# A change to a kernel

A Trainium2 kernel in Tile. Each change is traced through the code before it is run; then its result is given, and at the end why.

## The reference

~~~python
import numpy as np
import jax
import jax.numpy as jnp
def _softmax(x, axis=-1):
    return jax.nn.softmax(x, axis=axis)
def _gelu(x):
    return jax.nn.gelu(x, approximate=True)
def _silu(x):
    return jax.nn.silu(x)
def _sigmoid(x):
    return jax.nn.sigmoid(x)
def _layernorm(x, axis=-1, eps=1e-05):
    m = jnp.mean(x, axis=axis, keepdims=True)
    v = jnp.var(x, axis=axis, keepdims=True)
    return (x - m) / jnp.sqrt(v + eps)
def _scatter_add(tgt, idx, src, axis=0):
    return tgt.at[idx].add(src)
def _segment_sum(src, seg, n):
    return jax.ops.segment_sum(src, seg, n)
kernel_name = 'mk_seq_preln_d1_jaxref_r8_56d71a'
def setup_inputs(seed: int=0):
    np.random.seed(seed)
    _w = jnp.asarray
    def _L0_attn_setup():
        import math
        import jax, jax.numpy as jnp
        import numpy as np
        B, T, H = (2, 256, 128)
        NH, WINDOW = (16, 32)
        HD = H // NH
        key = jax.random.key(seed)
        ks = jax.random.split(key, 4)
        x = jax.random.normal(ks[0], (B, T, H), dtype=jnp.float32)
        W_qkv = jax.random.normal(ks[1], (H, 3 * H), dtype=jnp.float32) * (1.0 / math.sqrt(H))
        b_qkv = jnp.zeros((3 * H,), dtype=jnp.float32)
        W_out = jax.random.normal(ks[2], (H, H), dtype=jnp.float32) * (1.0 / math.sqrt(H))
        b_out = jnp.zeros((H,), dtype=jnp.float32)
        return {'x': x, 'W_qkv': W_qkv, 'b_qkv': b_qkv, 'W_out': W_out, 'b_out': b_out}
    _L0_attn_in = _L0_attn_setup()
    def _L0_ffn_setup():
        import jax, jax.numpy as jnp
        import numpy as np
        DIM = 128
        HID = 512
        E = 8
        TOPK = 2
        ALPHA = 2.0
        B, T = (1, 256)
        DOWN_SCALE = 0.01
        key = jax.random.key(seed)
        ks = jax.random.split(key, 8)
        s = 1.0 / np.sqrt(DIM)
        sh = 1.0 / np.sqrt(HID)
        return {'x': jax.random.normal(ks[0], (B, T, DIM), jnp.float32), 'w_router': jax.random.uniform(ks[1], (DIM, E), jnp.float32, -s, s), 'w_up': jax.random.uniform(ks[2], (E - 1, DIM, HID), jnp.float32, -s, s), 'w_gate': jax.random.uniform(ks[3], (E - 1, DIM, HID), jnp.float32, -s, s), 'w_down': jax.random.normal(ks[4], (E - 1, HID, DIM), jnp.float32) * DOWN_SCALE, 'ws_up': jax.random.uniform(ks[5], (DIM, HID), jnp.float32, -s, s), 'ws_gate': jax.random.uniform(ks[6], (DIM, HID), jnp.float32, -s, s), 'ws_down': jax.random.normal(ks[7], (HID, DIM), jnp.float32) * DOWN_SCALE}
    _L0_ffn_in = _L0_ffn_setup()
    _d = {'L0_attn_x': _L0_attn_in['x'], 'L0_attn_W_qkv': _L0_attn_in['W_qkv'], 'L0_attn_b_qkv': _L0_attn_in['b_qkv'], 'L0_attn_W_out': _L0_attn_in['W_out'], 'L0_attn_b_out': _L0_attn_in['b_out'], 'L0_ffn_w_router': _L0_ffn_in['w_router'], 'L0_ffn_w_up': _L0_ffn_in['w_up'], 'L0_ffn_w_gate': _L0_ffn_in['w_gate'], 'L0_ffn_w_down': _L0_ffn_in['w_down'], 'L0_ffn_ws_up': _L0_ffn_in['ws_up'], 'L0_ffn_ws_gate': _L0_ffn_in['ws_gate'], 'L0_ffn_ws_down': _L0_ffn_in['ws_down']}
    _x0 = _d['L0_attn_x']
    _d['L0_attn_x'] = jax.random.normal(jax.random.fold_in(jax.random.key(seed), 1), (8, 512, 128), dtype=_x0.dtype)
    del _x0
    return _d
def reference(L0_attn_x, L0_attn_W_qkv, L0_attn_b_qkv, L0_attn_W_out, L0_attn_b_out, L0_ffn_w_router, L0_ffn_w_up, L0_ffn_w_gate, L0_ffn_w_down, L0_ffn_ws_up, L0_ffn_ws_gate, L0_ffn_ws_down):
    def _L0_attn_ref(x, W_qkv, b_qkv, W_out, b_out):
        import math
        import jax, jax.numpy as jnp
        import numpy as np
        B, T, H = (2, 256, 128)
        NH, WINDOW = (16, 32)
        HD = H // NH
        b, t, h = x.shape
        qkv = x @ W_qkv + b_qkv
        qkv = qkv.reshape(b, t, 3, NH, HD)
        qkv = jnp.transpose(qkv, (2, 0, 3, 1, 4))
        q, k, v = (qkv[0], qkv[1], qkv[2])
        scores = jnp.einsum('bnid,bnjd->bnij', q, k) / math.sqrt(HD)
        idx = jnp.arange(t)
        diff = idx[:, None] - idx[None, :]
        mask = (diff < 0) | (diff >= WINDOW)
        scores = jnp.where(mask[None, None], -jnp.inf, scores)
        attn = jax.nn.softmax(scores, axis=-1)
        out = jnp.einsum('bnij,bnjd->bnid', attn, v)
        out = jnp.transpose(out, (0, 2, 1, 3)).reshape(b, t, h)
        return out @ W_out + b_out
    def _L0_ffn_ref(x, w_router, w_up, w_gate, w_down, ws_up, ws_gate, ws_down):
        import jax, jax.numpy as jnp
        import numpy as np
        DIM = 128
        HID = 512
        E = 8
        TOPK = 2
        ALPHA = 2.0
        B, T = (1, 256)
        DOWN_SCALE = 0.01
        logits = x @ w_router
        probs = jax.nn.softmax(logits.astype(jnp.float32), axis=-1).astype(logits.dtype)
        topk_vals, topk_idx = jax.lax.top_k(probs, TOPK)
        up = jnp.einsum('btd,edh->ebth', x, w_up)
        gate = jax.nn.silu(jnp.einsum('btd,edh->ebth', x, w_gate))
        exp_out = jnp.einsum('ebth,ehd->ebtd', up * gate, w_down)
        out = jnp.zeros_like(x)
        eids = jnp.arange(E - 1)
        for i in range(TOPK - 1):
            idx_i = topk_idx[..., i]
            sel = (idx_i[None, :, :] == eids[:, None, None]).astype(x.dtype)
            gathered = jnp.einsum('ebt,ebtd->btd', sel, exp_out)
            out = out + ALPHA * topk_vals[..., i:i + 1] * gathered
        shared = x @ ws_up * jax.nn.silu(x @ ws_gate) @ ws_down
        return out + shared
    x = L0_attn_x
    x = x + _L0_attn_ref(_layernorm(x, axis=-1), L0_attn_W_qkv, L0_attn_b_qkv, L0_attn_W_out, L0_attn_b_out)
    x = x + _L0_ffn_ref(_layernorm(x, axis=-1), L0_ffn_w_router, L0_ffn_w_up, L0_ffn_w_gate, L0_ffn_w_down, L0_ffn_ws_up, L0_ffn_ws_gate, L0_ffn_ws_down)
    return x
_drawn_inputs = setup_inputs
def setup_inputs(seed=0):
    import zlib
    import numpy as np
    out = dict(_drawn_inputs(seed))
    spreads = {'L0_attn_b_qkv': (0.0, 0.1), 'L0_attn_b_out': (0.0, 0.1)}
    factors = {'L0_ffn_w_router': 3.015,
     'L0_ffn_w_up': 2.869,
     'L0_ffn_w_gate': 2.977,
     'L0_ffn_w_down': 2.875}
    for name, (base, spread) in spreads.items():
        noise = np.random.default_rng([zlib.crc32(name.encode()), seed]).standard_normal(out[name].shape)
        drawn = base * np.exp(spread * noise) if base else spread * noise
        out[name] = jnp.asarray(drawn.astype(out[name].dtype))
    for name, factor in factors.items():
        out[name] = (out[name] * factor).astype(out[name].dtype)
    return out
~~~

## The kernel

This version passes the check below. Parts that the changes do not touch are left out, as marked.

~~~python
import math
from contextlib import ExitStack
import concourse.bass as bass
import concourse.tile as tile
from concourse import mybir
from concourse.bass import ds
from concourse.masks import make_identity
from concourse._compat import with_exitstack
F32 = mybir.dt.float32
F32R = mybir.dt.float32r
BF16 = mybir.dt.bfloat16
I32 = mybir.dt.int32
AF = mybir.ActivationFunctionType
ALU = mybir.AluOpType
AX = mybir.AxisListType
PSUM = bass.MemoryType.PSUM
DRAM = bass.MemoryType.DRAM
P = 128
NEG = -1.0e30
WARM = (10, 4, 6)
FILL = (0, 1, 1, 1, 1, 1, 1, 0, 2, 0, 1, 1, 0)
def attention(ctx, tc, ps, x, wpk_d, x2a, rows, x2nT, lg, ident, late_setup, filler, man):
    nc = tc.nc
    B, T, D = x.shape
    TH = 256
    HB = T // TH
    NT2 = TH // P
    NQ = TH // 32
    NH = B * HB
    NU = NH * 4
    KC = TH + 32
    SC = 1.0 / math.sqrt(8.0)
    with ExitStack() as c:
        w1 = c.enter_context(tc.tile_pool(name="a_w1", bufs=1))
        w2 = c.enter_context(tc.tile_pool(name="a_w2", bufs=2))
        w3 = c.enter_context(tc.tile_pool(name="a_w3", bufs=3))
        dp = c.enter_context(tc.tile_pool(name="a_dp", bufs=3, space=DRAM))
        dp1 = c.enter_context(tc.tile_pool(name="a_dp1", bufs=1, space=DRAM))
        st = {}
        nhalf = w1.tile([P, NT2], F32, name="nhalf")
        wpk = w1.tile([P, wpk_d.shape[1]], F32, name="wpk")
# ... lines 42 to 44 left out
        qb_t = [w1.tile([P, 2, 4, 4, TH], BF16, name=f"qbd{i}") for i in range(2)]
        kb_t = [w1.tile([P, 2, 4, KC], BF16, name=f"kb{i}") for i in range(2)]
        vs_t = [w1.tile([P, NT2, 288], F32, name=f"vs{i}") for i in range(2)]
        v2_t = [w1.tile([P, NQ * 144 + 56], F32, name=f"v2{i}") for i in range(2)]
        vd_t = [dp1.tile([T + 32, 288], F32, name=f"vd{i}") for i in range(3)]
        mk = w1.tile([P, 96], BF16, name="mk")
        def xslice(H):
            return x2a[:, NT2 * H : NT2 * H + NT2, :]
        def load_x(H):
            b, hf = divmod(H, HB)
            nc.sync.dma_start(xslice(H), x[b, TH * hf : TH * hf + TH].rearrange("(t p) d -> p t d", p=P))
        def ln_stats(src, H, tag, fast=False):
            st_ = w2.tile([P, NT2, 6], F32, tag=f"st{tag}", name=f"st{tag}_{H}")
            mv = w2.tile([P, NT2, 2], F32, tag=f"mv{tag}", name=f"mv{tag}_{H}")
            ve = w2.tile([P, NT2], F32, tag=f"ve{tag}", name=f"ve{tag}_{H}")
            rs = w2.tile([P, NT2], F32, tag=f"rs{tag}", name=f"rs{tag}_{H}")
            for t in range(NT2):
                nc.vector.bn_stats(st_[:, t, :], src[:, t])
            for t in range(NT2):
                nc.vector.bn_aggr(mv[:, t, :], st_[:, t, :])
            (nc.vector if fast else nc.gpsimd).tensor_scalar(ve, mv[:, :, 1], 1e-5, None, op0=ALU.add)
            nc.gpsimd.tensor_tensor(rs, ve, nhalf, op=ALU.pow)
            st["ln", tag, H] = mv, rs
        def ln_norm(src, dst, H, tag):
            mv, rs = st.pop(("ln", tag, H))
            for t in range(NT2):
                if t % 2 == 0 or H < 3:
                    nc.vector.tensor_scalar(
                        dst[:, t], src[:, t], mv[:, t, 0:1], rs[:, t : t + 1], op0=ALU.subtract, op1=ALU.mult
                    )
                    continue
                nm = w2.tile([P, 1], F32, tag=f"nm{tag}", name=f"nm{tag}_{H}")
                nc.vector.scalar_tensor_tensor(nm, mv[:, t, 0:1], -1.0, rs[:, t : t + 1], op0=ALU.mult, op1=ALU.mult)
                nc.scalar.activation(dst[:, t], src[:, t], AF.Identity, bias=nm, scale=rs[:, t : t + 1])
        def prep_n(H):
            xn = w2.tile([P, NT2, D], F32, tag="xn", name=f"xn{H}")
            ln_norm(xslice(H), xn, H, "a")
            st["xn", H] = xn
        def prep_b(H):
            xn = st.pop(("xn", H))
            pt = ps.tile([P, 512], F32, tag="m", bufs=2, name=f"pxT{H}")
            for t in range(NT2):
                nc.tensor.transpose(pt[:, P * t : P * t + P], xn[:, t], ident)
            xT = w2.tile([P, TH], F32, tag="xT", name=f"xT{H}")
            nc.scalar.copy(xT, pt[:, :TH])
            st["xT", H] = xT
            st["qk", H] = w2.tile([P, 2, 4, TH], BF16, tag="qk", name=f"qk{H}")
            st["d", H, 0] = dp.tile([2, P, 3, TH], BF16, tag="qd", name=f"qd{H}")
            if H % HB == 0:
                st["kd", H // HB] = dp.tile([2, P, 3, T], BF16, tag="kd", name=f"kd{H}")
            st["d", H, 1] = st["kd", H // HB][:, :, :, TH * (H % HB) : TH * (H % HB) + TH]
        def prep_c(H, w):
            pq = ps.tile([P, 512], F32, tag="m", bufs=2, name=f"pq{H}_{w}")[:, :TH]
            nc.tensor.matmul(pq, wqkv[:, P * w : P * w + P], st["xT", H], start=True, stop=True)
            p3 = st["qk", H][:, w]
            hi = p3[:, 2 * w]
            rm = w2.tile([P, TH], F32, tag="rm", name=f"rm{H}_{w}")
            ro = rm
            if w == 0:
                hi, ro, pq = (
                    hi.rearrange("p (q n) -> p n q", q=32),
                    rm.rearrange("p (q n) -> p n q", q=32),
                    pq.rearrange("p (n q) -> p n q", q=32),
                )
            nc.scalar.activation(hi, pq, AF.Identity, bias=bqk[:, w : w + 1])
            st["c", H, w] = (ro, pq, hi, rm)
        def prep_s(H, *ws, fast=False):
            r = []
            for w in ws:
                ro, pq, hi, rm = st.pop(("c", H, w))
                nc.vector.scalar_tensor_tensor(ro, pq, bqk[:, w : w + 1], hi, op0=ALU.add, op1=ALU.subtract)
                p3 = st["qk", H][:, w]
                h, h2, m, l = (p3[:, k] for k in ((0, 1, 2, 3), (2, 3, 1, 0))[w])
                (nc.scalar.copy if fast else nc.gpsimd.tensor_copy)(m, rm)
                r.append((rm, h, h2, m, l))
            for rm, h, h2, m, l in r:
                nc.vector.tensor_copy(h2, h)
            for rm, h, h2, m, l in r:
                (nc.vector if fast else nc.gpsimd).tensor_sub(l, rm, m)
        def write_qk(H, w):
            for k in (1, 0):
                o = k if w else 1 - k
                nc.sync.dma_start(st["d", H, w][k], st["qk", H][:, w, o : o + 3])
        def prep_d(H):
            xT = st.pop(("xT", H))
            pv = ps.tile([P, 512], F32, tag="m", bufs=2, name=f"pv{H}")
            for t in range(NT2):
                nc.tensor.matmul(
                    pv[:, P * t : P * t + P], xT[:, P * t : P * t + P], wqkv[:, 2 * P : 3 * P],
                    start=True, stop=True,
                )
            for g2 in range(2):
                nc.scalar.copy(
                    vs_t[H % 2].rearrange("p t (a gp b h e) -> p a b t gp h e", a=2, gp=2, b=2, e=9)[:, g2, g2][
                        :, :, :, :, 0:8
# ... lines 140 to 142 left out
        def write_v(H):
            b, hf = divmod(H, HB)
            nc.sync.dma_start(
                vd_t[b % 3][32 + TH * hf : 32 + TH * hf + TH, :].rearrange("(t p) e -> p t e", p=P), vs_t[H % 2]
            )
        def load_k(H):
            b, hf = divmod(H, HB)
            src = st["kd", b].rearrange("c (g r) s t -> (r s) (c g) t", g=4)
            o = 0 if hf else 32
            nc.sync.dma_start(
                kb_t[H % 2][0:96].rearrange("p c g t -> p (c g) t")[:, :, o:KC],
                src[:, :, TH * hf + o - 32 : TH * hf + TH],
            )
        def load_q(H):
            qb = qb_t[H % 2]
            for h4 in range(4):
                nc.sync.dma_start(
                    qb[24 * h4 : 24 * h4 + 24].rearrange("p c g h t -> p (c g) h t")[:, :, h4, :],
                    st["d", H, 0].rearrange("c (g h d) s t -> h (d s) (c g) t", g=4, h=4)[h4],
                )
        def load_v(H):
            b, hf = divmod(H, HB)
            vd = vd_t[b % 3]
            for g2 in range(2):
                src = bass.AP(
                    tensor=vd.tensor,
                    offset=vd.offset + TH * hf * 288 + g2 * 144,
                    ap=[[288, 64], [32 * 288, NQ], [1, 144]],
                )
                nc.sync.dma_start(
                    v2_t[H % 2][64 * g2 : 64 * g2 + 64, : 144 * NQ].rearrange("p (n e) -> p n e", e=144), src
                )
        def scores(i):
            H, n = divmod(i, 4)
            qb, kb = qb_t[H % 2], kb_t[H % 2]
            psc = ps.tile([P, 2, 4, 64], F32, tag="s", bufs=2, name=f"ps{i}")
# ... lines 179 to 190 left out
        def softmax_a(i):
            pss = st.pop(("ps", i)).rearrange("p j g c -> p (j g) c")
            mx = w3.tile([P, 8], F32, tag="mx", name=f"mx{i}")
            nc.vector.tensor_reduce(mx, pss, axis=AX.X, op=ALU.max)
            st["mx", i] = pss, mx
        def softmax_s(i):
            pss, mx = st.pop(("mx", i))
            sm = w3.tile([P, 8, 64], F32, tag="sm", name=f"sm{i}")
            nc.vector.tensor_tensor(sm, pss, mx.unsqueeze(2).broadcast_to([P, 8, 64]), op=ALU.subtract)
            st["sm", i] = sm
        def softmax_b(i):
            pe = w3.tile([P, 512], F32, tag="pe", name=f"pe{i}")
            nc.scalar.activation(pe, st.pop(("sm", i)).rearrange("p s c -> p (s c)"), AF.Exp, scale=SC)
            st["pe", i] = pe
        def transp(i):
            pe = st.pop(("pe", i))
            ptp = ps.tile([P, 512], F32, tag="t", bufs=2, name=f"pt{i}")
            for k in range(4):
                nc.tensor.transpose(ptp[:, P * k : P * k + P], pe[:, P * k : P * k + P], ident)
            st["ptp", i] = ptp
        def transp_b(i):
            pT = w3.tile([P, 512], F32, tag="pT", name=f"pT{i}")
            nc.scalar.copy(pT, st.pop(("ptp", i)))
            st["pT", i] = pT
        def attv(i):
# ... lines 216 to 218 left out
            pa = ps.tile([P, 2, 2, P], F32, tag="v", bufs=1, name=f"pa{i}")
# ... lines 220 to 229 left out
        def attv_b(i):
            pa = st.pop(("pa", i))
            if i % 2 == 0:
                st["av", i // 2] = w3.tile([P, 2, 8, 9], F32, tag="av", name=f"av{i}")
            av = st["av", i // 2]
            for h4 in range(4):
                nc.scalar.copy(
                    av[32 * h4 : 32 * h4 + 32, i % 2].rearrange("p (a b) e -> p a b e", b=2),
                    pa[32 * h4 : 32 * h4 + 32, :, :, :72].rearrange("p j a (b h e) -> p (j a) b h e", b=2, e=9)[
                        :, :, :, h4
                    ],
                )
        def post_a(k):
            avs = st["av", k].rearrange("p u s e -> p (u s) e")
            rc = w3.tile([P, 16], F32, tag="rc", name=f"rc{k}")
            nc.vector.reciprocal(rc, avs[:, :, 8])
            ob = w3.tile([P, 128], F32, tag="ob", name=f"ob{k}")
            nc.gpsimd.tensor_tensor(
                ob.rearrange("p (s e) -> p s e", e=8), avs[:, :, 0:8],
                rc.unsqueeze(2).broadcast_to([P, 16, 8]), op=ALU.mult,
            )
            st["ob", k] = ob
        def post_b(k):
            oT = w3.tile([P, 128], F32, tag="oT", name=f"oT{k}")
            nc.vector.transpose(oT, st.pop(("ob", k)))
            st["oT", k] = oT
        def post_c(k):
            po = ps.tile([P, 512], F32, tag="o", bufs=1, name=f"po{k}")
            nc.tensor.matmul(po[:, :D], st.pop(("oT", k)), wout, start=True, stop=True)
            st["po", k] = po
        def post_d(k):
            nc.vector.tensor_add(x2a[:, k], x2a[:, k], st.pop(("po", k))[:, :D])
        def add_bo(H):
            nc.gpsimd.tensor_add(xslice(H), xslice(H), bo.unsqueeze(1).broadcast_to([P, NT2, D]))
        def rsl(H):
            return rows[:, NT2 * H : NT2 * H + NT2, 0:D]
        def router(H):
            pt = ps.tile([P, 512], F32, tag="o", bufs=1, name=f"pyT{H}")
            for t in range(NT2):
                nc.tensor.transpose(pt[:, P * t : P * t + P], rsl(H)[:, t], ident)
            nc.scalar.copy(x2nT[:, TH * H : TH * H + TH], pt[:, :TH])
        def router_b(H):
            pl = ps.tile([P, 512], F32, tag="o", bufs=1, name=f"pl{H}")
            for t in range(NT2):
                k = NT2 * H + t
                nc.tensor.matmul(pl[:, 8 * t : 8 * t + 8], x2nT[:, P * k : P * k + P], wr, start=True, stop=True)
            nc.scalar.copy(
                lg[:, NT2 * H : NT2 * H + NT2, :], pl[:, : 8 * NT2].rearrange("p (t e) -> p t e", e=8)
            )
# ... lines 279 to 292 left out
        def zero_q(i, cc):
            nc.gpsimd.memset(qb_t[i][0:96, cc].bitcast(F32), 0.0)
        def ones_v(i):
            for g2 in range(2):
                nc.gpsimd.memset(
                    vs_t[i].rearrange("p t (a gp b h e) -> p a b t gp h e", a=2, gp=2, b=2, e=9)[:, g2, g2][
                        :, :, :, :, 8:9
                    ],
                    1.0,
                )
# ... lines 303 to 308 left out
        mkf = w1.tile([P, 64], F32, name="mkf")
        nc.vector.memset(mkf[96:128], 0.0)
        nc.vector.memset(vs_t[0], 0.0)
        def warm(n):
            st["warm"] = st.get("warm", 0) + 1
            pw = ps.tile([P, 512], F32, tag="o", bufs=1, name=f"warm{st['warm']}")
            for k in range(n):
                nc.tensor.matmul(
                    pw, nc.const_aps.tensor(1.0, [P, P], BF16), nc.const_aps.tensor(1.0, [P, 512], BF16),
                    start=True, stop=True,
                )
# ... lines 320 to 336 left out
        )
        nc.sync.dma_start(
            qb_t[1][96:128].rearrange("p c g h t -> p (c g) (h t)"), qi.broadcast_to([32, 8, 4 * TH])
        )
# ... lines 341 to 348 left out
        bvb = w1.tile([P, P], F32, name="bvb")
# ... lines 350 to 363 left out
        pb = ps.tile([P, 512], F32, tag="o", bufs=1, name="pb")
        nc.tensor.matmul(pb[:, :D], bvb, wout, start=True, stop=True)
        nc.vector.tensor_add(bo, bo, pb[:, :D])
        prep_c(1, 1)
# ... lines 368 to 392 left out
        def ok(H):
            return 0 <= H < NH
        def even(i, d):
            return i >= d and (i - d) % 2 == 0 and (i - d) // 2 < 2 * NH
        for i in range(NU + len(FILL)):
            H, n = divmod(i, 4)
            if i == NU:
                man1.close()
                man.enter_context(tc.manual_schedule(engines={mybir.EngineType.PE}))
            if 0 <= i - 4 < NU:
                attv_b(i - 4)
# ... lines 404 to 412 left out
            if even(i, 8):
                post_d((i - 8) // 2)
            if n in (2, 3) and H and ok(H + 2):
                prep_s(H + 2, 3 - n)
            if n == 0 and ok(H + 4):
                load_x(H + 4)
            if n == 1 and i > 1 and ok(H + 3):
                ln_stats(xslice(H + 3), H + 3, "a")
            if n == 0 and ok(H - 3):
                ln_stats(xslice(H - 3), H - 3, "b")
            if n == 0 and H and ok(H + 2):
                prep_b(H + 2)
            if n in (1, 2) and H and ok(H + 2):
                prep_c(H + 2, 2 - n)
            if n == 3 and ok(H + 2):
                prep_d(H + 2)
            if n == 2 and ok(H - 3):
                router(H - 3)
            if n == 0 and ok(H - 4):
                router_b(H - 4)
            if n == 3 and ok(H + 3):
                prep_n(H + 3)
            if n == 1 and ok(H - 3):
                ln_norm(xslice(H - 3), rsl(H - 3), H - 3, "b")
            if n == 3 and ok(H + 2):
                write_qk(H + 2, 1)
            if n == 0 and H and ok(H + 1):
                write_qk(H + 1, 0)
                write_v(H + 1)
                load_k(H + 1)
            if n == 1 and H and ok(H + 1):
                load_q(H + 1)
            if n == 3 and ok(H + 1):
                load_v(H + 1)
            if n == 1 and ok(H):
                add_bo(H)
            if i < NU:
# ... lines 450 to 456 left out
            if i == 1:
                ln_stats(xslice(3), 3, "a")
            if 0 <= i - 3 < NU:
                attv(i - 3)
            if even(i, 7):
                post_c((i - 7) // 2)
            if i >= NU:
                filler(FILL[i - NU])
            if i >= 13 and i % 4 == 1:
                late_setup((i - 13) // 4)
SL = 256
HL = 128
RF = (3,3,0)
LEFT = 2
EARLY = (8,)
def ffn(ctx, tc, ps, sh, x2a, rows, x2nT, lg, ident, xs_d, w_ug, w_down, out, NT, NH):
    nc = tc.nc
    D = 128
    NB = NT // P
    U32 = mybir.dt.uint32
    NE = w_ug.shape[0]
    NF = max((NT + (HL - 1) * (NE - j) - j) // SL for j in range(NE + 1))
    NS = NF + NE
    split, filler, sg_t, man, shs = sh
    with ExitStack() as c:
        w1 = c.enter_context(tc.tile_pool(name="b_w1", bufs=1))
        w2 = c.enter_context(tc.tile_pool(name="b_w2", bufs=2))
        w3 = c.enter_context(tc.tile_pool(name="b_w3", bufs=3))
        w6 = c.enter_context(tc.tile_pool(name="b_w6", bufs=6))
        S3 = [P, NB, 8]
        k8 = w1.tile([P, 8], F32, name="k8")
        nc.gpsimd.iota(k8, pattern=[[-1, 8]], base=8, channel_multiplier=0, allow_small_or_imprecise_dtypes=True)
        sid = w1.tile([P, NS], F32, name="sid")
# ... lines 490 to 493 left out
        pid = w1.tile([P, 1], F32, name="pid")
        nc.gpsimd.iota(pid, pattern=[[0, 1]], base=0, channel_multiplier=1, allow_small_or_imprecise_dtypes=True)
        uo = w1.tile([P, 2, P], BF16, name="uo")
        uof = w1.tile([P, P], F32, name="uof")
# ... lines 498 to 501 left out
        smk = w1.tile([P, 8, NB], F32, name="smk")
        nc.vector.memset(smk, 1.0)
        nc.vector.memset(smk[:, :, 0:1], 0.0)
        def t3(n):
            return w1.tile(S3, F32, name=n)
        mx = w1.tile([P, NB], F32, name="r_mx")
# ... lines 508 to 511 left out
        km = w1.tile([P, NB], F32, name="r_km")
        nc.vector.tensor_reduce(km, oh, axis=AX.X, op=ALU.max)
        nc.vector.tensor_tensor(oh, oh, km.unsqueeze(2).broadcast_to(S3), op=ALU.is_equal)
        ohb = w1.tile(S3, BF16, name="r_ohb")
        nc.vector.tensor_copy(ohb, oh)
        filler(RF[0])
        ex = t3("r_ex")
        nc.gpsimd.tensor_tensor(ex, lg, mx.unsqueeze(2).broadcast_to(S3), op=ALU.subtract)
        with tc.issue_after(shs["silu"].ins):
            nc.scalar.activation(ex.rearrange("p b e -> p (b e)"), ex.rearrange("p b e -> p (b e)"), AF.Exp)
        filler(RF[1])
        pr = ps.tile([P, 2, NB * 8], F32, tag="o", bufs=1, name="pr")
        for i in range(2):
            nc.tensor.matmul(
                pr[:, i], uo[:, i], ohb.rearrange("p b e -> p (b e)"), start=True, stop=True
            )
        tot = w1.tile([P, 8, NB], F32, name="r_tot")
        nc.vector.tensor_copy(tot, pr[:, 1].rearrange("p (b e) -> p e b", e=8))
        prt = w1.tile([P, 8, NB], F32, name="r_prt")
        nc.vector.tensor_tensor(prt, pr[:, 0].rearrange("p (b e) -> p e b", e=8), tot, op=ALU.subtract)
        inc = w1.tile([P, 8, NB], F32, name="r_inc")
# ... lines 533 to 536 left out
        one8 = w1.tile([P, 8], F32, name="r_one8")
        nc.vector.memset(one8, 1.0)
        def blocks(n, sc, of):
            i = w1.tile([P, 8], I32, name=f"r_{n}i")
            nc.vector.tensor_scalar(i, inc[:, :, NB - 1], sc, of, op0=ALU.mult, op1=ALU.add)
            f = w1.tile([P, 8], F32, name=f"r_{n}f")
            nc.vector.tensor_copy(f, i)
            return f
        def sums(n, f):
            u = w1.tile([P, 8], F32, name=f"r_{n}u")
            nc.vector.tensor_tensor_scan(u, one8, f, 0.0, op0=ALU.mult, op1=ALU.add)
            return u
        nc.vector.tensor_add(prt, prt, inc)
        hf = blocks("h", 1.0 / HL, 0.5 - 0.5 / HL)
        hu = sums("h", hf)
        base = w1.tile([P, 8], F32, name="r_base")
        nc.vector.tensor_sub(base, hu, hf)
        nc.vector.memset(base[:, 7:8], float(NH))
        ps3 = t3("r_ps3")
        nc.vector.scalar_tensor_tensor(
            ps3.rearrange("p b e -> p e b"), base.unsqueeze(2).broadcast_to([P, 8, NB]), float(HL), prt,
            op0=ALU.mult, op1=ALU.add,
        )
        nc.vector.tensor_mul(ps3, ps3, oh)
        posf = w1.tile([P, NB], F32, name="r_posf")
        nc.vector.tensor_reduce(posf, ps3, axis=AX.X, op=ALU.add)
        pos = w1.tile([P, NB], U32, name="r_pos")
        last = nc.vector.tensor_copy(pos, posf)
        sm = w1.tile([P, NB], F32, name="r_sm")
        nc.vector.tensor_reduce(sm, ex, axis=AX.X, op=ALU.add)
        nc.vector.reciprocal(sm, sm)
        nc.vector.tensor_scalar(rows[:, :, D + 1], sm, 2.0, None, op0=ALU.mult)
        pf = blocks("p", 1.0 / SL, -0.5 / SL)
        of = w1.tile([P, 8], F32, name="r_of")
        nc.vector.scalar_tensor_tensor(of, pf, -2.0, hf, op0=ALU.mult, op1=ALU.add)
        pu, ou = sums("p", pf), sums("o", of)
        npu = w1.tile([P, 2], I32, name="r_npu")
        nc.vector.tensor_copy(npu[:, 0:1], pu[:, 6:7])
        nc.vector.tensor_copy(npu[:, 1:2], ou[:, 6:7])
        nc.vector.tensor_scalar(of, of, float(HL), None, op0=ALU.mult)
        nc.vector.tensor_scalar(pf, pf, float(SL), None, op0=ALU.mult)
        cmp = w1.tile([P, NS, 7], F32, name="r_cmp")
        sta = w1.tile([P, NS], F32, name="r_sta")
        nc.vector.tensor_scalar(sta[:, 0:NF], sid[:, 0:NF], float(SL), None, op0=ALU.mult)
        nc.vector.tensor_scalar(sta[:, NF:], sid[:, NF:], float(HL), pf[:, 0:1], op0=ALU.mult, op1=ALU.add)
        for o, n, t in ((0, NF, pu), (NF, NE, ou)):
            nc.vector.tensor_tensor(
                cmp[:, o : o + n], sid[:, o : o + n].unsqueeze(2).broadcast_to([P, n, 7]),
                t[:, 0:7].unsqueeze(1).broadcast_to([P, n, 7]), op=ALU.is_ge,
            )
        eidf = w1.tile([P, NS], F32, name="r_eidf")
        nc.vector.tensor_reduce(eidf, cmp[:, :, 0:6], axis=AX.X, op=ALU.add)
        eid = w1.tile([P, NS], I32, name="r_eid")
        nc.vector.tensor_copy(eid, eidf)
        wix = w1.tile([P, NS], U32, name="r_wix")
        nc.vector.tensor_scalar(eidf, eidf, float(P), pid, op0=ALU.mult, op1=ALU.add)
# ... lines 593 to 595 left out
        stf = w1.tile([P, NS], F32, name="r_stf")
        nc.vector.tensor_reduce(stf, cmp, axis=AX.X, op=ALU.add)
        nc.vector.tensor_add(stf, stf, sta)
        sti = w1.tile([P, NS], I32, name="r_sti")
        nc.vector.tensor_scalar(sti, stf, float((NH - 2) * HL), None, op0=ALU.min)
        wd = w1.tile([P, NE, 4, D], F32, name="wd")
        for e in range(NE):
            nc.sync.dma_start(wd[:, e], w_down[e].rearrange("(c p) d -> p c d", p=P))
        wrow = w_ug.rearrange("e p i n -> (e p) (i n)")
        scat = []
        st = {}
        NT2 = SL // P
        def rows_of(s):
            return SL if s < NF else HL
        def sl_load(s):
            xs = w6.tile([P, NT2, 132], F32, tag="xs", name=f"xs{s}")
            r = nc.sync.value_load(sti[0:1, s : s + 1], min_val=0, max_val=(NH - 2) * HL)
            n = rows_of(s)
            nc.sync.dma_start(xs[:, 0 : n // P], xs_d[ds(r, n), :].rearrange("(t p) c -> p t c", p=P))
            st["xs", s] = xs
        def sl_gather(s):
            wf = w3.tile([P, 2 * 512], F32, tag="wf", name=f"wf{s}")
            nc.gpsimd.indirect_dma_start(
                wf, None, wrow, bass.IndirectOffsetOnAxis(ap=wix[:, s : s + 1], axis=0),
                bounds_check=NE * P - 1, oob_is_err=False,
            )
            st["wf", s] = wf
        def sl_split(s):
            if rows_of(s) == HL:
                return
            wf = st.pop(("wf", s))
            wh = w2.tile([P, 2, 2 * 512], F32R, tag="wh", name=f"wh{s}")
            nc.scalar.copy(wh[:, 0], wf)
            nc.vector.tensor_sub(wh[:, 1], wf, wh[:, 0].bitcast(F32))
            st["wh", s] = wh
        def sl_x(s):
            xs = st["xs", s]
            pt = ps.tile([P, SL], F32, tag="o", bufs=1, name=f"sx{s}")
            n = rows_of(s)
            for t in range(n // P):
                nc.tensor.transpose(pt[:, P * t : P * t + P], xs[:, t, 0:D], ident)
            if n == HL:
                xf = w3.tile([P, HL], F32, tag="xsf", name=f"xsf{s}")
                nc.scalar.copy(xf, pt[:, 0:HL])
                st["xh", s] = xf
                return
            xh = w3.tile([P, 2, SL], F32R, tag="xsh", name=f"xsh{s}")
            nc.scalar.copy(xh[:, 0], pt)
            nc.vector.tensor_sub(xh[:, 1], pt, xh[:, 0].bitcast(F32))
            st["xh", s] = xh
        def sl_up(s, q):
            n = rows_of(s)
            xh = st["xh", s]
            w = st["wf", s] if n == HL else st["wh", s]
            if q == 0:
                st["hT", s] = w3.tile([P, 4, SL], F32, tag="ehT", name=f"ehT{s}")
            pu = []
            for i in (1, 0):
                p = ps.tile([P, 2, SL], F32, tag="ms"[q], bufs=2, name=f"eu{s}_{q}_{i}")
                for c in range(2):
                    o = 512 * i + P * (2 * q + c)
                    if n == HL:
                        nc.tensor.matmul(p[:, c, 0:HL], w[:, o : o + P], xh, start=True, stop=True)
                        continue
                    for k, (a, d) in enumerate(((0, 0), (0, 1), (1, 0))):
                        nc.tensor.matmul(p[:, c], w[:, a, o : o + P], xh[:, d], start=k == 0, stop=k == 2)
                pu.append(p[:, :, 0:n])
            sg = sg_t(f"e{s}_{q}").rearrange("p (c n) -> p c n", c=2)[:, :, 0:n]
            nc.scalar.activation(sg, pu[0], AF.Silu)
            nc.vector.tensor_mul(st["hT", s][:, 2 * q : 2 * q + 2, 0:n], pu[1], sg)
        def sl_down(s):
            xs, hT = st.pop(("xs", s)), st.pop(("hT", s))
            ev = nc.tensor.value_load(eid[0:1, s : s + 1], min_val=0, max_val=NE - 1)
            yo = w3.tile([P, NT2, D], F32, tag="yo", name=f"yo{s}")
            for t in range(rows_of(s) // P):
                py = ps.tile([P, D], F32, tag="vt"[t], bufs=t + 1, name=f"ey{s}_{t}")
                for k in range(4):
                    nc.tensor.matmul(
                        py, hT[:, k, P * t : P * t + P], wd[:, ds(ev, 1), k, :].rearrange("p o n -> p (o n)"),
                        start=k == 0, stop=k == 3,
                    )
                nc.vector.tensor_scalar(yo[:, t], py, xs[:, t, D + 1 : D + 2], None, op0=ALU.mult)
                o = nc.gpsimd.indirect_dma_start(
                    out, bass.IndirectOffsetOnAxis(ap=xs[:, t, D : D + 1].bitcast(U32), axis=0), yo[:, t], None,
                    bounds_check=NT - 1, oob_is_err=False, compute_op=ALU.add,
                )
                for j in scat:
                    tc.declare_no_dep(o.ins, j.ins, reason="distinct rows")
                scat.append(o)
        sc = []
        for k in range(NB):
            i = nc.gpsimd.indirect_dma_start(
                xs_d, bass.IndirectOffsetOnAxis(ap=pos[:, k : k + 1], axis=0), rows[:, k, :], None,
                bounds_check=NH * HL - 1, oob_is_err=False,
            )
            for j in sc:
                tc.declare_no_dep(i.ins, j.ins, reason="distinct rows")
            sc.append(i)
            if k in EARLY:
                sl_gather(EARLY.index(k))
        def slots(q):
            LA = 3
            for s in q[:LA]:
                if ("wf", s) not in st:
                    with tc.issue_after(sc[-1].ins) if q[0] == 0 else ExitStack():
                        sl_gather(s)
                sl_load(s)
            if q[0] == 0:
                filler(64 - LEFT - shs["done"])
                rg = man
            else:
                rg = ExitStack()
                rg.enter_context(tc.manual_schedule(engines={mybir.EngineType.PE}))
            sl_split(q[0])
            with rg:
                sl_x(q[0])
                filler(LEFT if q[0] == 0 else 0)
                for i in range(len(q) + 1):
                    for s in q[i + LA : i + LA + 1]:
                        sl_load(s)
                        sl_gather(s)
                    nxt = q[i + 1 : i + 2]
                    for s in nxt:
                        with ExitStack() as late:
                            if s == 1:
                                for k in ("silu", "mul"):
                                    late.enter_context(tc.issue_after(shs[k].ins))
                            sl_split(s)
                    for s in q[i : i + 1]:
                        sl_up(s, 0)
# ... lines 726 to 733 left out
        full, odd = (nc.values_load(npu[0:1, i : i + 1], min_val=0, max_val=m) for i, m in ((0, NF), (1, NE)))
        for cnt, lo, hi, o in ((full, F0, F0 + 1, 0), (full, F0 + 1, NF, 0), (odd, O0, NE, NF)):
            with tc.If(cnt > lo):
                slots([*range(o + lo, o + hi)])
@with_exitstack
def tile_block(
    ctx: ExitStack,
    tc: tile.TileContext,
    x, wpk, w_ug, w_down, ws_ug, ws_down,
    out,
):
    nc = tc.nc
    B, T, D = x.shape
    NT = B * T
    NH = (NT + w_ug.shape[0] * (HL - 1)) // HL + 2
    cp = ctx.enter_context(tc.tile_pool(name="cp", bufs=1))
    dr = ctx.enter_context(tc.tile_pool(name="dr", bufs=1, space=DRAM))
    ident = cp.tile([P, P], F32, name="ident")
    x2a = cp.tile([P, NT // P, D], F32, name="x2a")
    rows = cp.tile([P, NT // P, 132], F32, name="rows")
    x2nT = cp.tile([P, NT], F32, name="x2nT")
    lg = cp.tile([P, NT // P, 8], F32, name="lg")
    z = cp.tile([P, 132], F32, name="z")
    xs_d = dr.tile([NH * HL, 132], F32, name="xs_d")
    ps = ctx.enter_context(tc.tile_pool(name="ps", bufs=1, space=PSUM))
    shp = ctx.enter_context(tc.tile_pool(name="shp", bufs=1))
    wsh = shp.tile([P, 2, 2, 512], F32R, name="wsh")
    wsd = shp.tile([P, 4, D], F32, name="wsd")
    def sg_t(n):
        return shp.tile([P, 512], F32, tag="sg", bufs=3, name=f"sg{n}")
    def xh_t(b):
        return shp.tile([P, 2, 512], F32R, tag="xh", bufs=2, name=f"xh{b}")
    def hT_t(b):
        return shp.tile([P, 4, 512], F32, tag="hT", bufs=2, name=f"hT{b}")
    def split(src, hi, lo, k):
        (nc.scalar.copy if k % 2 == 0 else nc.gpsimd.tensor_copy)(hi, src)
        nc.vector.tensor_sub(lo, src, hi.bitcast(F32))
    shs = {"done": 0}
    outf = out.rearrange("b t d -> (b t) d")
    def sh_split(b):
        xh = xh_t(b)
        split(x2nT[:, 512 * b : 512 * b + 512], xh[:, 0], xh[:, 1], 0)
        hT = hT_t(b)
        return xh, hT
    def sh_hidden(b, hc, xh, hT):
        pu = []
        for i in (1, 0):
            p = ps.tile([P, 512], F32, tag="ms"[hc % 2], bufs=2, name=f"su{b}_{hc}_{i}")
            for k, (a, d) in enumerate(((0, 0), (0, 1), (1, 0))):
                nc.tensor.matmul(
                    p, wsh[:, i, a, P * hc : P * hc + P], xh[:, d], start=k == 0, stop=k == 2
                )
            pu.append(p)
        sg = sg_t(f"{b}_{hc}")
        shs["silu"] = nc.scalar.activation(sg, pu[0], AF.Silu)
        shs["mul"] = nc.vector.tensor_mul(hT[:, hc], pu[1], sg)
    def sh_down(b, hT, t):
        if t == 0:
            shs["py"] = ps.tile([P, 4, D], F32, tag="v", bufs=1, name=f"sy{b}")
        py = shs["py"]
        for hc in range(4):
            nc.tensor.matmul(
                py[:, t], hT[:, hc, P * t : P * t + P], wsd[:, hc], start=hc == 0, stop=hc == 3
            )
        if t < 3:
            return
        nc.vector.tensor_add(x2a[:, 4 * b : 4 * b + 4], x2a[:, 4 * b : 4 * b + 4], py)
        nc.sync.dma_start(
            outf[512 * b : 512 * b + 512].rearrange("(t p) d -> p t d", p=P), x2a[:, 4 * b : 4 * b + 4]
        )
    def chunks():
        prev = None
        nbk = NT // 512
        for b in range(nbk + 1):
            cur = (b,) + sh_split(b) if b < nbk else None
            if cur:
                sh_hidden(b, 0, *cur[1:])
                yield
            if prev:
                for t in range(4):
                    sh_down(prev[0], prev[2], t)
                    yield
            if cur:
                for hc in range(1, 4):
                    sh_hidden(b, hc, *cur[1:])
                    yield
            prev = cur
    gen = chunks()
    def filler(n):
        for _ in range(n):
            next(gen, None)
            shs["done"] += 1
    NXC = 8
    def late_setup(k):
        if k == 0:
            nc.vector.memset(z, 0.0)
            nc.gpsimd.iota(z[:, D : D + 1].bitcast(I32), pattern=[[0, 1]], base=1 << 20, channel_multiplier=0)
            nc.gpsimd.iota(rows[:, :, D : D + 1].bitcast(I32), pattern=[[P, NT // P], [0, 1]], base=0, channel_multiplier=1)
            nc.vector.memset(rows[:, :, D + 2 :], 0.0)
            for i in range(2):
                shs[i] = sg_t(f"w{i}")
                nc.sync.dma_start(shs[i], ws_ug[:, i])
            nc.sync.dma_start(wsd, ws_down.rearrange("(c p) d -> p c d", p=P))
        elif k <= NXC:
            nb = NH * HL // P
            o, e = nb * (k - 1) // NXC, nb * k // NXC
            nc.sync.dma_start(
                xs_d[P * o : P * e].rearrange("(s p) c -> p s c", p=P), z.unsqueeze(1).broadcast_to([P, e - o, 132])
            )
            if k < 3:
                nc.scalar.copy(wsh[:, k - 1, 0], shs[k - 1])
            elif k < 5:
                nc.vector.tensor_sub(wsh[:, k - 3, 1], shs[k - 3], wsh[:, k - 3, 0].bitcast(F32))
    man = ExitStack()
    attention(ctx, tc, ps, x, wpk, x2a, rows, x2nT, lg, ident, late_setup, filler, man)
    ffn(
        ctx, tc, ps, (split, filler, sg_t, man, shs), x2a, rows, x2nT, lg, ident, xs_d,
        w_ug, w_down, out.rearrange("b t d -> (b t) d"), NT, NH,
    )
def layout(i):
    import numpy as np
    def perm(w):
        return w.reshape((4, 4, 8) + w.shape[1:]).swapaxes(0, 1).reshape(w.shape)
    i = {k.split("_", 2)[2]: np.asarray(v) for k, v in i.items()}
    bq, bk, bv = i["b_qkv"].reshape(3, 128)
# ... lines 859 to 864 left out
    )
    return {
        "x": i["x"], "wpk": wpk, "w_ug": np.stack([i["w_up"], i["w_gate"]], axis=2), "w_down": i["w_down"],
        "ws_ug": np.stack([i["ws_up"], i["ws_gate"]], axis=1), "ws_down": i["ws_down"],
    }
_OUTS = [((8, 512, 128), "float32")]
def kernel(**inputs):
    import numpy as _np
    import concourse.bacc as _bacc
    import concourse.tile as _tile
    from concourse import mybir as _mybir
    from concourse.bass_utils import run_bass_kernel_spmd as _run
    nc = _bacc.Bacc("TRN2", target_bir_lowering=False, num_devices=1)
    arrays, args = {}, []
    for name, a in layout(inputs).items():
        a = _np.ascontiguousarray(a)
        arrays[f"in_{name}_dram"] = a
        args.append(nc.dram_tensor(f"in_{name}_dram", a.shape, _mybir.dt.from_np(a.dtype), kind="ExternalInput").ap())
    for i, (shape, dtype) in enumerate(_OUTS):
        dt = _mybir.dt.from_np(_np.dtype(dtype))
        args.append(nc.dram_tensor(f"out_{i}_dram", shape, dt, kind="ExternalOutput").ap())
    with _tile.TileContext(nc, schedule_with_timeline_sim=True) as tc:
        tile_block(tc, *args)
    r = _run(nc, [arrays], core_ids=[0])
    got = tuple(r.results[0][f"out_{i}_dram"] for i in range(len(_OUTS)))
    return got[0]
~~~

## The check

Each version is built for the chip and then run in the instruction-level simulator with its race detector on. The run must end, and the outputs must be finite and agree with the reference within bounds. A version can fail by a data race, a semaphore race, a deadlock, NaN or inf, wrong values, a read of memory that it has not written, or a refusal by the build. The simulator fills memory that was never written with NaN and refuses most reads of bytes that still belong to an earlier tile. Tile gives a tile its slot at its first write; tiles of one tag take their slots in the order in which the code first writes them, while other ready work may be reordered; a deadlock over slots is found when the kernel is built. The race detector takes semaphore waits and drains, with what follows from them, as order. Queue order serves between TensorE's matmuls and transposes, except in the row-tile case below; on another engine it does not order a compute instruction's write after an earlier compute instruction's read, whatever the distance. It also counts as data races, when nothing orders them, two engines on one PSUM bank and 32-partition quadrant, reads included; two matmuls from different row tiles of one tiling mode into one bank and quadrant; and two Pool instructions in which different Q7 cores both read or both write the same 16 partitions, the cores being counted from each operand's start partition. A wait on an engine's compute instruction covers its earlier compute instructions. Most reads of SBUF or PSUM bytes last written under another tensor's name are refused, padding included.

## Change 1, to the kernel above

~~~diff
--- before.py
+++ after.py
@@ -18,7 +18,7 @@
 P = 128
 NEG = -1.0e30
 WARM = (10, 4, 6)
-FILL = (0, 1, 1, 1, 1, 1, 1, 0, 2, 0, 1, 1, 0)
+FILL = (1, 1, 0, 1, 1, 1, 1, 0, 2, 0, 1, 1, 0)
 def attention(ctx, tc, ps, x, wpk_d, x2a, rows, x2nT, lg, ident, late_setup, filler, man):
     nc = tc.nc
     B, T, D = x.shape
@@ -466,8 +466,9 @@
                 late_setup((i - 13) // 4)
 SL = 256
 HL = 128
-RF = (3,3,0)
-LEFT = 2
+SPL = range(3, 7)
+RF = (4, 3)
+LEFT = 1
 EARLY = (8,)
 def ffn(ctx, tc, ps, sh, x2a, rows, x2nT, lg, ident, xs_d, w_ug, w_down, out, NT, NH):
     nc = tc.nc
@@ -561,7 +562,7 @@
         posf = w1.tile([P, NB], F32, name="r_posf")
         nc.vector.tensor_reduce(posf, ps3, axis=AX.X, op=ALU.add)
         pos = w1.tile([P, NB], U32, name="r_pos")
-        last = nc.vector.tensor_copy(pos, posf)
+        nc.vector.tensor_copy(pos, posf)
         sm = w1.tile([P, NB], F32, name="r_sm")
         nc.vector.tensor_reduce(sm, ex, axis=AX.X, op=ALU.add)
         nc.vector.reciprocal(sm, sm)
@@ -701,12 +702,16 @@
                         sl_gather(s)
                 sl_load(s)
             if q[0] == 0:
-                filler(64 - LEFT - shs["done"])
+                filler(64 + len(SPL) - LEFT - shs["done"])
                 rg = man
             else:
                 rg = ExitStack()
                 rg.enter_context(tc.manual_schedule(engines={mybir.EngineType.PE}))
-            sl_split(q[0])
+            with ExitStack() as late:
+                if q[0] == 0:
+                    for k in ("silu", "mul"):
+                        late.enter_context(tc.issue_after(shs[k].ins))
+                sl_split(q[0])
             with rg:
                 sl_x(q[0])
                 filler(LEFT if q[0] == 0 else 0)
@@ -758,13 +763,12 @@
     ps = ctx.enter_context(tc.tile_pool(name="ps", bufs=1, space=PSUM))
     shp = ctx.enter_context(tc.tile_pool(name="shp", bufs=1))
     wsh = shp.tile([P, 2, 2, 512], F32R, name="wsh")
-    wsd = shp.tile([P, 4, D], F32, name="wsd")
+    wsf = shp.tile([P, 4, D], F32, name="wsf")
+    wsd = shp.tile([P, 2, 4, D], F32R, name="wsd")
     def sg_t(n):
         return shp.tile([P, 512], F32, tag="sg", bufs=3, name=f"sg{n}")
     def xh_t(b):
         return shp.tile([P, 2, 512], F32R, tag="xh", bufs=2, name=f"xh{b}")
-    def hT_t(b):
-        return shp.tile([P, 4, 512], F32, tag="hT", bufs=2, name=f"hT{b}")
     def split(src, hi, lo, k):
         (nc.scalar.copy if k % 2 == 0 else nc.gpsimd.tensor_copy)(hi, src)
         nc.vector.tensor_sub(lo, src, hi.bitcast(F32))
@@ -773,8 +777,7 @@
     def sh_split(b):
         xh = xh_t(b)
         split(x2nT[:, 512 * b : 512 * b + 512], xh[:, 0], xh[:, 1], 0)
-        hT = hT_t(b)
-        return xh, hT
+        return xh, []
     def sh_hidden(b, hc, xh, hT):
         pu = []
         for i in (1, 0):
@@ -786,18 +789,41 @@
             pu.append(p)
         sg = sg_t(f"{b}_{hc}")
         shs["silu"] = nc.scalar.activation(sg, pu[0], AF.Silu)
-        shs["mul"] = nc.vector.tensor_mul(hT[:, hc], pu[1], sg)
-    def sh_down(b, hT, t):
-        if t == 0:
-            shs["py"] = ps.tile([P, 4, D], F32, tag="v", bufs=1, name=f"sy{b}")
+        hf = shp.tile([P, 512], F32, tag="hf", bufs=5, name=f"hf{b}_{hc}")
+        shs["mul"] = nc.vector.tensor_mul(hf, pu[1], sg)
+        if b not in SPL:
+            hT.append(hf)
+            return
+        h = shp.tile([P, 2, 512], F32R, tag="hT", bufs=5, name=f"hT{b}_{hc}")
+        nc.scalar.copy(h[:, 0], hf)
+        shs["mul"] = nc.vector.tensor_sub(h[:, 1], hf, h[:, 0].bitcast(F32))
+        hT.append(h)
+    def sh_down(b, hT, q):
+        if q == 0:
+            shs["py"] = ps.tile([P, 512], F32, tag="v", bufs=1, name=f"sy{b}")
         py = shs["py"]
-        for hc in range(4):
-            nc.tensor.matmul(
-                py[:, t], hT[:, hc, P * t : P * t + P], wsd[:, hc], start=hc == 0, stop=hc == 3
-            )
-        if t < 3:
-            return
-        nc.vector.tensor_add(x2a[:, 4 * b : 4 * b + 4], x2a[:, 4 * b : 4 * b + 4], py)
+        for k in range(4 if b not in SPL else 3):
+            if b not in SPL:
+                nc.tensor.matmul(
+                    py[:, P * q : P * q + P], hT[k][:, P * q : P * q + P], wsf[:, k],
+                    start=k == 0, stop=k == 3,
+                )
+            else:
+                nc.tensor.matmul(
+                    py, wsd[:, k // 2, q], hT[q][:, k % 2], start=q == 0 and k == 0, stop=q == 3 and k == 2
+                )
+        if q == 3 and b in SPL:
+            shs["yT"] = sg_t(f"y{b}")
+            nc.scalar.copy(shs["yT"], py)
+    def sh_out(b):
+        py = shs["py"]
+        if b in SPL:
+            py = ps.tile([P, 512], F32, tag="t", bufs=2, name=f"sz{b}")
+            for t in range(4):
+                nc.tensor.transpose(py[:, P * t : P * t + P], shs["yT"][:, P * t : P * t + P], ident)
+        nc.vector.tensor_add(
+            x2a[:, 4 * b : 4 * b + 4], x2a[:, 4 * b : 4 * b + 4], py.rearrange("p (t d) -> p t d", t=4)
+        )
         nc.sync.dma_start(
             outf[512 * b : 512 * b + 512].rearrange("(t p) d -> p t d", p=P), x2a[:, 4 * b : 4 * b + 4]
         )
@@ -806,16 +832,21 @@
         nbk = NT // 512
         for b in range(nbk + 1):
             cur = (b,) + sh_split(b) if b < nbk else None
-            if cur:
-                sh_hidden(b, 0, *cur[1:])
-                yield
-            if prev:
-                for t in range(4):
-                    sh_down(prev[0], prev[2], t)
+            sp = prev and prev[0] in SPL
+            for hc in range(4):
+                if cur:
+                    sh_hidden(b, hc, *cur[1:])
                     yield
-            if cur:
-                for hc in range(1, 4):
-                    sh_hidden(b, hc, *cur[1:])
+                if prev and hc == 0:
+                    for k in range(4):
+                        sh_down(prev[0], prev[2], k)
+                        if sp or k < 3:
+                            yield
+                    if not sp:
+                        sh_out(prev[0])
+                        yield
+                if sp and hc == 1:
+                    sh_out(prev[0])
                     yield
             prev = cur
     gen = chunks()
@@ -833,17 +864,21 @@
             for i in range(2):
                 shs[i] = sg_t(f"w{i}")
                 nc.sync.dma_start(shs[i], ws_ug[:, i])
-            nc.sync.dma_start(wsd, ws_down.rearrange("(c p) d -> p c d", p=P))
+            nc.sync.dma_start(wsf, ws_down.rearrange("(c p) d -> p c d", p=P))
         elif k <= NXC:
             nb = NH * HL // P
             o, e = nb * (k - 1) // NXC, nb * k // NXC
             nc.sync.dma_start(
                 xs_d[P * o : P * e].rearrange("(s p) c -> p s c", p=P), z.unsqueeze(1).broadcast_to([P, e - o, 132])
             )
-            if k < 3:
-                nc.scalar.copy(wsh[:, k - 1, 0], shs[k - 1])
-            elif k < 5:
-                nc.vector.tensor_sub(wsh[:, k - 3, 1], shs[k - 3], wsh[:, k - 3, 0].bitcast(F32))
+            if k < 7:
+                w = (k - 1) // 2
+                hi, lo = (wsh[:, w, i] if w < 2 else wsd[:, i] for i in range(2))
+                src = shs[w] if w < 2 else wsf
+                if k % 2:
+                    nc.scalar.copy(hi, src)
+                else:
+                    nc.vector.tensor_sub(lo, src, hi.bitcast(F32))
     man = ExitStack()
     attention(ctx, tc, ps, x, wpk, x2a, rows, x2nT, lg, ident, late_setup, filler, man)
     ffn(
~~~

### Trace

1. Hunks in order.
- `FILL` moves one filler step from i=66 to i=64. `SPL = range(3, 7)`, `RF = (4, 3)`, `LEFT = 1`.
- `last =` is dropped.
- `slots`: the filler target becomes 64+4-1, and the first `sl_split` is issued after `shs["silu"]` and `shs["mul"]`.
- `wsf` (F32) and `wsd` (F32R, hi/lo) replace the old `wsd`; `hT_t` goes.
- `sh_hidden`: new tag "hf" and tag "hT" in `shp`, `bufs=5` each.
- `sh_down`: two forms into PSUM tag "v", plus `yT` from tag "sg". New `sh_out` uses PSUM tag "t".
- `chunks`: new order of yields.
- `late_setup`: loads `wsf`; the splits take k=1..6.

2. Yield count. b=0 gives 4. With `prev` not in SPL (b=1,2,3): 4 hidden + 3 + 1 = 8 each, 24. With `prev` in SPL (b=4..7): 4+4+1 = 9 each, 36. b=8 has no `cur` and prev=7: 4. The total is 68 = 64+len(SPL). `filler(67 - done)` and `filler(1)` give 68 calls, and call 68 runs `sh_down(7, ., 3)` and `sh_out(7)`. All eight blocks are stored.

3. Do early fillers read data before it is written? NH=16, NU=64, i runs to 76. `FILL` sums to 10. Steps fall at i=64 (H0,0), 65 (H0,1), 67 (H0,2), 68 (H0,3), 69 (split 1, H1,0), 70 (D0,0), 72 (D0,1 and D0,2), 74 (D0,3 and out 0), 75 (H1,1). `x2nT[:, 0:512]` comes from `router(0)` and `router(1)` at i=14 and 18, and block 1 from i=22 and 26. `x2a[:, 0:4]` was last read by `ln_norm` for H=1 at i=17. `late_setup(k)` runs at i=13+4k, so k=6 at i=37 finishes `wsd` well ahead of step 1.

4. PSUM tag "v", `bufs=1`. `attv(i-3)` last writes `pa63` at i=66 and `attv_b(63)` reads it at i=67; `sy0` is first written at i=70. Both tiles are 2 KiB, one bank. `sy{b}` is released by the add in `sh_out` or by `nc.scalar.copy(shs["yT"], py)`, both traced before D(b+1,0).

5. Tags "m" and "s" at i=64. H0,0 takes both "m" slots. The last earlier "m" tiles are `pq15_0`, read by `prep_s` at i=55, and `pv15`, copied at i=55. H0,1 at i=65 takes both "s" slots, so `ps62` and `ps63` must be released by `softmax_s`. The calls to `softmax_s` are left out. If `softmax_s(63)` is traced at i=65, H0,1's matmuls wait; its inputs come from `scores(63)`, traced before i=64, and from VectorE. H0,2 at i=67 reuses "m", freed by H0,0's silu and mul.

6. Tag "hf", 5 slots. Writes: hf0_0..3, hf1_0 fill five. D0,0..3 each read all of hf0_k. hf1_1, the sixth, is traced after D0,3 and takes a released slot. At b=3: hf2_0..3 live, hf3_0 is the fifth, then D2 frees four. For SPL blocks `hf` is read at once by the copy and the subtract. At b=7, hf7_0..3 are held until D7, four live. Never more than five.

7. Tag "hT", 5 slots. h3_0..3 and h4_0 fill five; D3,q reads `hT[q]`; h4_1 follows D3,3. The same holds for b=5 and 6. b=7 writes none.

8. Tag "sg", 3 slots. `shs[0]` and `shs[1]` are released at k=2 and k=4. At b=4: sg4_0, y3, sg4_1, then `sh_out(3)` reads y3, then sg4_2. At most three are outstanding, and y3's readers precede the next request. Could a `sl_up` tile take a slot while y is held? `sl_up` is traced after call 68, when y6 is long consumed.

9. Values, non-SPL form. `hT[k][:, P*q:...]` is [hidden k, tokens q] and `wsf[:, k]` is [hidden k, d], giving [token, d] summed over k. Four groups share one bank. The Trainium skill, "PSUM — Partial Sum Buffer", states that a first matmul clears written-bits and not data, so each finished group keeps its values. No two groups are open at once.

10. Values, SPL form. k=0,1,2 give (`wsd` 0, h 0), (0, 1), (1, 0): hi·hi, hi·lo, lo·hi. `wsd[:, a, q]` is [hidden q, d], `hT[q][:, .]` is [hidden q, 512 tokens], so `py` is [d, 512], one bank. `start` is set only at q=0, k=0. Other matmuls between the yields go to other banks, because `sy` is live. For b=3, D3,0..3 lie at calls 30 to 33. `sh_out` transposes each [d, 128 tokens] block to [token, d] at column 128t, which matches `"p (t d) -> p t d"` and `x2a[:, 4b+t]`.

11. `late_setup`. w=(k-1)//2 gives 0,0,1,1,2,2; odd k copies hi, even k subtracts. The generator picks `wsh[:, w, i]` or `wsd[:, i]`, shape [P,4,D] like `wsf`. `wsf` is an F32 DMA destination, so no cast is asked of the sync queue. ScalarE and VectorE write the F32R halves in SBUF; the subtracts have two SBUF inputs starting at partition 0.

12. PSUM tag "t". `sz` is [P,512] with `bufs=2`, equal to `ptp`; the bank count stays m2+s2+t2+v1+o1 = 8. `sz` has one PSUM reader, the VectorE add, with one PSUM input.

13. `issue_after` on the first `sl_split`. `shs["silu"]` and `shs["mul"]` are then H7,3 (call 64), since calls 65 to 67 are D7,0..2. A cycle needs H7,3 to depend on `sl_split(0)`. Its inputs are `xh7`, `wsh` and slots freed by earlier shared steps. `sl_x(0)` is traced later and only consumes. The Exp edge after `filler(4)` points to an earlier silu. No cycle shows. The end of `slots` is left out.

14. SBUF per partition. `shp` before: wsh 8192, wsd 2048, sg 6144, xh 8192, hT 16384 = 40960. After: wsh 8192, wsf 2048, wsd 4096, sg 6144, xh 8192, hf 10240, hT 20480 = 59392, growth 18432. `cp`: 512+16384+16896+16384+1024+528 ≈ 51744. Attention `w1`: qb 32768, kb 9216, vs 4608, v2 9664, small tiles about 1100, `wpk` and the left-out tiles perhaps 3 to 6 KiB: about 62500. `w2`: xn 2048, xT 2048, qk 8192, rm 2048, stats under 1 KiB: 15200. `w3`: sm, pe, pT 18432, av 1728, ob and oT 3072, small 300: 23500. Sum about 212300, against about 212992 usable, which is within 5 KiB, so the estimate needs tightening.

15. Tightening `w1`: 32768+9216+4608+9664 = 56256; mk 192, mkf 256, bvb 512, nhalf 32 give 57248. `w2`: 14336 plus stats 2·(128+64+64+64+64) = 768, 15104. `w3`: 18432+1728+3072+96+192 = 23520. `cp` with `z` padded: 51744. With `shp`: 57248+15104+23520+51744+59392 = 207008. The SBUF page of the Trainium skill gives about 208 KiB, leaving about 5,800 for `wpk` and lines 42 to 44, which are left out. `wqkv`, `wout` and `wr` need 520 fp32 columns, 2080 bytes, plus biases. `ffn`: `w1` wd 14336 plus at most 14500, `w2` 16384, `w3` 12288+6144+1536+24576+3072 = 47616, `w6` 6336, total about 99200; with 111136 that is about 210300, roughly 2.6 KiB under the limit.

16. Weighing. Counts, slots, layouts and accumulation groups all close. The open risk is SBUF space in the `ffn` phase, a narrow fit by the printed tiles, then a slot cycle under the manual TensorE order. The riskiest new access is the SPL group spanning four yields in `sy`, closed by `start=q == 0 and k == 0` on a tile of its own. A pass is expected.

Verdict before the run: it passes the check (chance of passing: 66 in 100).

### Result

The version passed the check.

## Why change 1 passed

A near version produced NaN or inf:

~~~text
output 0 (8, 512, 128): relative error nan (under 2e-2 is asked for); farthest at (7, 0, 0): nan for 1.9374260902404785; 65536 of 524288 elements are not finite
~~~

From that version to this one (the hunks that bear on the fault; 7 others are left out):

~~~diff
--- before.py
+++ after.py
@@ -467,7 +467,7 @@
 SL = 256
 HL = 128
-SPL = 8
-RF = (3,3,0)
-LEFT = 2
+SPL = range(3, 7)
+RF = (4, 3)
+LEFT = 1
 EARLY = (8,)
 def ffn(ctx, tc, ps, sh, x2a, rows, x2nT, lg, ident, xs_d, w_ug, w_down, out, NT, NH):
@@ -703,10 +703,14 @@
                 sl_load(s)
             if q[0] == 0:
-                filler(64 + NB // 4 - SPL - LEFT - shs["done"])
+                filler(64 + len(SPL) - LEFT - shs["done"])
                 rg = man
             else:
                 rg = ExitStack()
                 rg.enter_context(tc.manual_schedule(engines={mybir.EngineType.PE}))
-            sl_split(q[0])
+            with ExitStack() as late:
+                if q[0] == 0:
+                    for k in ("silu", "mul"):
+                        late.enter_context(tc.issue_after(shs[k].ins))
+                sl_split(q[0])
             with rg:
                 sl_x(q[0])
@@ -830,22 +833,19 @@
         for b in range(nbk + 1):
             cur = (b,) + sh_split(b) if b < nbk else None
-            if cur:
-                sh_hidden(b, 0, *cur[1:])
-                yield
-            if prev:
-                for t in range(4):
-                    sh_down(prev[0], prev[2], t)
+            sp = prev and prev[0] in SPL
+            for hc in range(4):
+                if cur:
+                    sh_hidden(b, hc, *cur[1:])
                     yield
-            if prev and prev[0] < SPL:
-                sh_out(prev[0])
-            if cur:
-                sh_hidden(b, 1, *cur[1:])
-                yield
-            if prev and prev[0] >= SPL:
-                sh_out(prev[0])
-                yield
-            if cur:
-                for hc in range(2, 4):
-                    sh_hidden(b, hc, *cur[1:])
+                if prev and hc == 0:
+                    for k in range(4):
+                        sh_down(prev[0], prev[2], k)
+                        if sp or k < 3:
+                            yield
+                    if not sp:
+                        sh_out(prev[0])
+                        yield
+                if sp and hc == 1:
+                    sh_out(prev[0])
                     yield
             prev = cur
~~~

The weakest point is the count of `filler` calls against the yields of `chunks`. The rule comes from the code: `next(gen, None)` traces only up to the next `yield`, so work after the last yield reached is never emitted.

In the near version `SPL = 8` makes the target `64 + NB // 4 - SPL`, which is 64 calls. Its yields number 4 + 7·8 + 4 = 64. The last one follows `sh_down(prev[0], prev[2], t)` for block 7, and `if prev and prev[0] < SPL: sh_out(prev[0])` stands after it. `sh_out(7)` is never traced, so rows 3584 to 4095 of `outf` get no plain store. That is 512·128 = 65536 elements starting at (7, 0, 0), as the message reports. They keep the simulator's NaN fill.

In this version `if sp or k < 3: yield` skips the yield after the fourth `sh_down`, and `if not sp:` runs `sh_out(prev[0])` before yielding. The yields total 4 + 3·8 + 4·9 + 4 = 68, equal to `64 + len(SPL)`, so call 68 stores block 7. The kernel before the change was safe because `sh_down` itself did the add and the store at t = 3, ahead of its yield.

The trace in hindsight. The forecast was right. Step 2 decided it: 68 yields against 68 calls, with `sh_out(7)` inside call 68.

Step 15 is false: the `w3` term "24576" for `ehT` should be 4·256·4·3 = 12288, so `w3` is 35328, not "47616". The `ffn` phase comes to at most about 198000 bytes, more than 14 KiB under the limit, not "2.6 KiB". Step 16's "narrow fit" for `ffn` falls with it; the tighter phase is attention, with about 5,800 bytes left before `wpk` and the unprinted tiles.

Steps 5, 13, 14 and 15 rested on left-out lines or guessed sizes. The result settles the SBUF space and slot-cycle doubts; a chip was not run.

To carry over. When a generator is advanced by a fixed number of `next` calls and its yields are moved, count the yields per block against the calls, and check that the last block's store stands before the last yield reached.
